# A change to a kernel

A Trainium2 kernel in Tile for eight cores. Each change is traced through the code before it is run; then its result is given, and at the end why.

## The inputs

From the reference program:

~~~python
kernel_name = 'mk_perceiver_d1_seqx_r2_40a6de'
~~~

The reference program's inputs, by name, type and shape, before any split over the cores:

~~~text
x: bfloat16 [4, 128, 512]
ctx_1024: bfloat16 [4, 2048, 512]
L0_xattn_Wq: bfloat16 [512, 512]
L0_xattn_bq: bfloat16 [512]
L0_xattn_Wk: bfloat16 [512, 512]
L0_xattn_bk: bfloat16 [512]
L0_xattn_Wv: bfloat16 [512, 512]
L0_xattn_bv: bfloat16 [512]
L0_xattn_Wo: bfloat16 [512, 512]
L0_xattn_bo: bfloat16 [512]
L0_attn_Wq: bfloat16 [512, 512]
L0_attn_Wk: bfloat16 [512, 512]
L0_attn_Wv: bfloat16 [512, 512]
L0_attn_Eq: bfloat16 [129, 32]
L0_attn_Ek: bfloat16 [129, 32]
L0_attn_Ev: bfloat16 [129, 32]
L0_ffn_Wq: bfloat16 [512, 512]
L0_ffn_bq: bfloat16 [512]
L0_ffn_Wk: bfloat16 [512, 512]
L0_ffn_bk: bfloat16 [512]
L0_ffn_Wv: bfloat16 [512, 512]
L0_ffn_bv: bfloat16 [512]
L0_ffn_Wp: bfloat16 [512, 512]
L0_ffn_bp: bfloat16 [512]
L0_ffn_Wr: bfloat16 [15, 512]
L0_ffn_br: bfloat16 [15]
L0_ffn_Ws: bfloat16 [2, 512]
L0_ffn_bs: bfloat16 [2]
L0_ffn_temperature: bfloat16 [16, 1, 1]
L0_ffn_query_embedding: bfloat16 [16, 1, 32]
~~~

## The kernel

This version passes the check below. Parts that the changes do not touch are left out, as marked.

~~~python
import math
import concourse.bass as bass
import concourse.tile as tile
from concourse import mybir
from concourse.kernels.custom_comms.mesh import tile_mesh_allgather_device
BF = mybir.dt.bfloat16
F32 = mybir.dt.float32
ALU = mybir.AluOpType
ACT = mybir.ActivationFunctionType
AX = mybir.AxisListType
GROUPS = [list(range(8))]
BAD_BELOW = 32768.0
SC = 1.0 / math.sqrt(32.0)
def input_shard_spec():
    return {
        "x": (("core_a", "core_b"), None, None),
        "ctx_1024": (None, ("core_a", "core_b", "hbm"), None),
        "L0_attn_Wq": (None, "hbm"),
        "L0_attn_Wk": (None, "hbm"),
        "L0_attn_Wv": (None, "hbm"),
    }
def kernel(tc, ins, outs):
    nc = tc.nc
    PE, DVE, SA, PO, SP = nc.tensor, nc.vector, nc.scalar, nc.gpsimd, nc.sync
# ... lines 25 to 29 left out
    def alltoall(cc, sem, dst, src):
        cc.remote_dma_broadcast_einops(dst[:], src[:].rearrange("p b h g q -> p (b h) (g q)"), remote_sem=sem,
                                       rearrange="R p S f -> S p R f")
        cc.wait_inc(sem, 16, acquire=[dst[:]])
    with tc.sbuf_pool(name="const", bufs=1) as cp, \
# ... lines 35 to 38 left out
        class Late:
            after = None
            def dma_start(self, **kw):
                d = nc.sync.dma_start(**kw)
                tc.add_manual_dep(d.ins, self.after, mybir.DependencyInfo(mybir.DependencyClass.Sync,
                                                                          mybir.DependencyReason.SCHED_ONLY))
                return d
        LT = Late()
        def load_w(name, cols=512, eng=SP):
            t = cp.tile([128, 4, cols], BF, name=name + "_sb")
            eng.dma_start(out=t[:], in_=ins[name].rearrange("(c p) n -> p c n", p=128))
            return t
        def load_bc(name, n, parts=128, eng=SP):
            t = cp.tile([parts, n], BF, name=name + "_bc")
            eng.dma_start(out=t[:], in_=ins[name].rearrange("(o n) -> o n", o=1).to_broadcast([parts, n]))
            return t
        def load_pp(name, eng=SP):
            t = cp.tile([128, 4], BF, name=name + "_pp")
            with nc.allow_non_contiguous_dma(reason="bias"):
                eng.dma_start(out=t[:], in_=ins[name].rearrange("(c p) -> p c", p=128))
            return t
        xb_sb = cp.tile([128, 512], BF, name="xb_sb")
        SP.dma_start(out=xb_sb[:], in_=xf_d)
        nc.scalar.preload_act_table_set("natural_log_exp_and_others")
        ctx_sb = s1.tile([128, 8, 512], BF, name="ctx_sb")
# ... lines 64 to 66 left out
        wk_x = cp.tile([128, 4, 512], BF, name="wk_x")
# ... lines 68 to 74 left out
        bk_x = cp.tile([128, 4], F32, name="bk_xf")
        zer = cp.tile([128, 512], BF, name="zer")
        DVE.memset(zer[:], 0.0)
        repl = cp.tile([128, 4, 4, 32], BF, name="repl")
        qb = cp.tile([128, 4, 2, 32, 4], BF, name="qb")
        kb = cp.tile([128, 4, 2, 32, 4], BF, name="kb")
        onb = cp.tile([128, 4], BF, name="onb")
        v2 = cp.tile([128, 8, 33], BF, name="v2")
        v3 = cp.tile([128, 16, 33], BF, name="v3")
        idh = cp.tile([128, 64], BF, name="idh")
        blk = cp.tile([128, 128], BF, name="blk")
        qz = cp.tile([128, 4, 2, 128], BF, name="qz")
        epst = cp.tile([128, 1], F32, name="epst")
        PO.memset(epst[:], 1e-5)
        ident = cp.tile([128, 128], BF, name="ident")
# ... lines 90 to 93 left out
        selk = cp.tile([128, 256], BF, name="selk")
        selk1 = cp.tile([1, 256], BF, name="selk1")
        selq = cp.tile([128, 256], BF, name="selq")
        selq1 = cp.tile([1, 256], BF, name="selq1")
# ... lines 98 to 121 left out
        ev_d = nc.dram_tensor("ev_ext", [256, 32], BF)
        evt = cp.tile([128, 128, 32], BF, name="evt")
        ones1 = cp.tile([1, 128], BF, name="ones1")
        PO.memset(ones1[:], 1.0)
        def layernorm(dst, src, n, eng=DVE):
            st = dp.tile([128, 6], F32, name="ln_st")
            mv = dp.tile([128, 2], F32, name="ln_mv")
            rs = dp.tile([128, 1], F32, name="ln_rs")
            DVE.bn_stats(out=st[:n], in_=src)
            DVE.bn_aggr(out=mv[:n], in_=st[:n])
            SA.activation(out=rs[:n], in_=mv[:n, 1:2], func=ACT.Ln, bias=epst[:n])
            SA.activation(out=rs[:n], in_=rs[:n], func=ACT.Exp, scale=-0.5)
            DVE.tensor_scalar(out=dst, in0=src, scalar1=mv[:n, 0:1], scalar2=rs[:n], op0=ALU.subtract, op1=ALU.mult)
        def inv_std(mv):
            rs = dp.tile([128, 1], F32, name="ln_rs")
            dg = dp.tile([128, 128], BF, name="ln_dg")
            SA.activation(out=rs[:], in_=mv[:, 1:2], func=ACT.Ln, bias=epst[:])
            SA.activation(out=rs[:], in_=rs[:], func=ACT.Exp, scale=-0.5)
            SA.activation(out=dg[:], in_=ident[:], func=ACT.Copy, scale=rs[:])
            return dg
        def transpose_scaled(pool, names, xc, dg, dst):
            pts = [pool.tile([128, 2, 128], F32, name=n) for n in names]
            for c in range(4):
                PE.matmul(pts[c // 2][:, c % 2, :], lhsT=xc[:, c * 128:(c + 1) * 128], rhs=dg[:], start=c % 2 == 0,
                          stop=True, skip_group_check=True)
            DVE.tensor_copy(out=dst[:, 0:2, :], in_=pts[0][:])
            SA.copy(out=dst[:, 2:4, :], in_=pts[1][:])
        osb = [cp.tile([128, 4, 2, 4, 64], BF, name="osb%d" % k) for k in range(2)]
        orx = [cp.tile([128, 8, 256], BF, name="orx%d" % k) for k in range(2)]
        evn = [0]
        def evac(out, in_):
            evn[0] += 1
            if evn[0] % 2:
                SA.copy(out=out, in_=in_)
            else:
                DVE.tensor_copy(out=out, in_=in_)
        with tc.psum_pool(name="ps1", bufs=3) as pp, tc.psum_pool(name="ps1s", bufs=2) as sp_, \
                tc.psum_pool(name="ps1d", bufs=1) as dpp:
            wm = pp.tile([128, 512], F32, name="pa")
            for j in range(8):
                PE.matmul(wm[:], lhsT=zer[:, 0:128], rhs=zer[:], start=True, stop=True)
            ctxT = s1.tile([128, 4, 8, 128], BF, name="ctxT")
            def ctx_transpose(t):
                if t in (2, 3):
                    pt = sp_.tile([128, 16, 128], BF, name="s")[:, 0:4]
                else:
                    pt = pp.tile([128, 4, 128], BF, name="pa")
                for c in range(4):
                    PE.transpose(out=pt[:, c, :], in_=ctx_sb[:, t, c * 128:(c + 1) * 128], identity=ident[:])
                (SA.copy if t in (0, 2, 5, 7) else DVE.tensor_copy)(out=ctxT[:, :, t, :], in_=pt[:, :, :])
            xn = s1.tile([128, 512], BF, name="xn")
            layernorm(xn[:], xb_sb[:], 128)
            for t in range(4):
                ctx_transpose(t)
            xnT = s1.tile([128, 4, 64], BF, name="xnT")
            pt = pp.tile([128, 4, 64], F32, name="pa")
            for c in range(4):
                PE.matmul(pt[:, c, :], lhsT=xn[:, c * 128:(c + 1) * 128], rhs=idh[:], start=c == 0, stop=True,
                          skip_group_check=True)
            DVE.tensor_copy(out=xnT[:], in_=pt[:])
            SA.copy(out=bk_x[:], in_=bk_xb[:])
            kT = s1.tile([128, 4, 8, 128], BF, name="kT")
            def kproj(kc, m):
                ps = pp.tile([128, 512], F32, name="pa")
                for c in range(4):
                    PE.matmul(ps[:], lhsT=wk_x[:, c, m * 128:(m + 1) * 128],
                              rhs=ctxT[:, c, kc * 4:(kc + 1) * 4, :], start=c == 0, stop=c == 3)
                dst = kT[:, m, kc * 4:(kc + 1) * 4, :].rearrange("p b k -> p (b k)")
                if (m == 0 and kc == 0) or m % 2 and (kc or m == 1):
                    SA.activation(out=dst, in_=ps[:], func=ACT.Identity, bias=bk_x[:, m:m + 1], scale=1.0)
                else:
                    DVE.tensor_scalar(out=dst, in0=ps[:], scalar1=bk_x[:, m:m + 1], scalar2=None, op0=ALU.add)
            kproj(0, 0)
            ps = pp.tile([128, 4, 64], F32, name="pa")
# ... lines 196 to 200 left out
            qT = s1.tile([128, 4, 64], BF, name="qT")
            qdone = DVE.tensor_add(out=qT[:], in0=ps[:], in1=bq_x[:].unsqueeze(2).to_broadcast([128, 4, 64]))
            qall = cp.tile([128, 8, 256], BF, name="qall")
# ... lines 204 to 206 left out
            ekq = cp.tile([128, 64], BF, name="ekq")
            ekq1 = cp.tile([1, 64], BF, name="ekq1")
# ... lines 209 to 214 left out
            ev = cp.tile([128, 32], BF, name="ev")
            ev1 = cp.tile([1, 32], BF, name="ev1")
# ... lines 217 to 225 left out
            bk_fb = cp.tile([128, 4], BF, name="bk_fb")
            qe = cp.tile([128, 4], BF, name="qe")
            temp = cp.tile([128, 4], BF, name="temp")
# ... lines 229 to 236 left out
            brs = cp.tile([1, 17], BF, name="brs")
            LT.dma_start(out=brs[:, 0:15], in_=ins["L0_ffn_br"].rearrange("(o n) -> o n", o=1))
            LT.dma_start(out=brs[:, 15:17], in_=ins["L0_ffn_bs"].rearrange("(o n) -> o n", o=1))
            wrs = cp.tile([17, 512], BF, name="wrs")
            LT.dma_start(out=wrs[0:15, :], in_=ins["L0_ffn_Wr"][:, :])
            LT.dma_start(out=wrs[15:17, :], in_=ins["L0_ffn_Ws"][:, :])
            v = s1.tile([128, 8, 512], BF, name="v")
            def vproj(t):
                ps = pp.tile([128, 512], F32, name="pa")
                for c in range(4):
                    PE.matmul(ps[:], lhsT=ctxT[:, c, t, :], rhs=wv_x[:, c, :], start=c == 0, stop=c == 3)
                DVE.tensor_add(out=v[:, t, :], in0=ps[:], in1=bv_x[:])
            Eall = s1.tile([128, 4 * 4096 + 512], BF, name="Eall")
            E = [Eall[:, u * 4096:(u + 1) * 4096].rearrange("p (t i m b q) -> p t i m b q", t=4, i=2, m=2, b=4)
# ... lines 251 to 253 left out
            def scores(i):
# ... lines 255 to 257 left out
                s = sp_.tile([128, 2, 2, 4, 64], F32, name="s")
# ... lines 259 to 261 left out
                if i < 14:
                    eh = dp.tile([128, 512], BF, name="eh%d" % (i % 2))
# ... lines 264 to 266 left out
            def quarter(i):
                if i >= 14:
                    eh = dp.tile([128, 512], BF, name="eh%d" % (i % 2))
                    DVE.tensor_add(out=eh[:], in0=et[i][:, 0:512], in1=et[i][:, 512:1024])
                    et[i] = eh
                eg = dp.tile([128, 256], BF, name="eg")
                DVE.tensor_add(out=eg[:], in0=et[i][:, 0:256], in1=et[i][:, 256:512])
                et[i] = eg
            def density(i):
                u, t = divmod(i, 4)
                n = 4
                if t == 0:
                    dens[u] = dpp.tile([128, 64], F32, name="den_ps")
                for j in range(n):
                    PE.matmul(dens[u][:], lhsT=ident[:], rhs=et[i][:, j * 64:(j + 1) * 64],
                              start=(t == 0 and j == 0), stop=(t == 3 and j == n - 1))
                if t == 3 and u < 3:
                    norm(u)
            ones_need = cp.tile([1, 1], F32, name="ones_need")
            PO.memset(ones_need[:], BAD_BELOW)
            onesc = cp.tile([128, 1], F32, name="onesc")
            PO.memset(onesc[:], 1.0)
            okf = cp.tile([128, 4, 64], F32, name="okf")
            def score_mm(s, u, t):
                qh, kc = divmod(u, 2)
                mp, ip = divmod(t, 2)
                for mm in range(2):
                    m = mp * 2 + mm
                    for b in range(4):
                        for j in range(2):
                            r = 32 * (ip * 2 + j)
                            PE.matmul(s[:, j, mm, b, :], lhsT=kT[r:r + 32, m, kc * 4 + b, :],
                                      rhs=qall[r:r + 32, b * 2 + qh, m * 64:(m + 1) * 64],
                                      start=(mm == 0 and b == 0), stop=True, skip_group_check=True)
            def flags(u, rb):
                f = okf[:, u, :]
                if u == 3:
                    DVE.tensor_scalar(out=f, in0=rb[:, 0, :], scalar1=1e-30, scalar2=None, op0=ALU.is_ge)
                    DVE.scalar_tensor_tensor(out=f, in0=rb[:, 0, :], scalar=1e25, in1=f, op0=ALU.is_le, op1=ALU.mult)
                    return
                lo = dp.tile([128, 64], F32, name="flo")
                PO.tensor_scalar(out=lo[:], in0=rb[:, 0, :], scalar1=1e-30, scalar2=None, op0=ALU.is_ge)
                PO.tensor_scalar(out=f, in0=rb[:, 0, :], scalar1=1e25, scalar2=None, op0=ALU.is_le)
                PO.tensor_mul(out=f, in0=f, in1=lo[:])
            def verdict():
                fc = pp.tile([1, 256], F32, name="pa")
                PE.matmul(fc[:], lhsT=onesc[:], rhs=okf[:].rearrange("p k q -> p (k q)"), start=True, stop=True)
                return fc
            def decide(fc):
                cnt = cp.tile([1, 1], F32, name="cnt")
                bad = cp.tile([1, 1], mybir.dt.int32, name="bad")
                junk = cp.tile([1, 256], F32, name="junk")
                SA.activation(out=junk[:], in_=fc[:], func=ACT.Identity, accum_out=cnt[:])
                SA.activation(out=bad[:], in_=cnt[:], func=ACT.Relu, scale=-1.0, bias=ones_need[0:1, :])
                return bad
            def guard(bad):
                reg = nc.values_load(bad[0:1, 0:1], min_val=0, max_val=2 ** 31 - 1)
                with tc.If(reg != 0, preferred_fallthrough_block=False):
                    safe()
            sf = s1.tile([128, 4, 64], F32, name="sf")
            qm = s1.tile([128, 4, 64], BF, name="qm")
            mxs = s1.tile([128, 4, 64], F32, name="mxs")
            dsm = s1.tile([128, 4, 64], F32, name="dsm")
            red = s1.tile([128, 64], F32, name="red")
            def safe():
                kTf = kT[:].rearrange("p m t k -> p (m t k)")
                qf = qall[:].rearrange("p r f -> p (r f)")
                vf = v[:].rearrange("p t n -> p (t n)")
                of = osb[0][:].rearrange("p b h g q -> p (b h g q)")
                pf = [pos[bp][:].rearrange("p b m q -> p (b m q)") for bp in range(2)]
                mf = mxs[:].rearrange("p k q -> p (k q)")
                df = dsm[:].rearrange("p k q -> p (k q)")
                def heads(off):
                    return Eall[:, bass.ds(off, 2048)].rearrange("p (i y) -> p i y", i=4)[:, :, 0:64]
                def four(n):
                    qh, kc, m, b = n // 32, (n // 16) % 2, (n // 4) % 4, n % 4
                    for i in range(4):
                        r = slice(32 * i, 32 * i + 32)
                        DVE.tensor_copy(out=qm[r, i, :], in_=qf[r, bass.ds(b * 512 + m * 64 + qh * 256, 64)])
                    PE.matmul(s[:].rearrange("p i q -> p (i q)"),
                              lhsT=kTf[:, bass.ds(m * 1024 + kc * 512 + b * 128, 128)],
                              rhs=qm[:].rearrange("p i q -> p (i q)"), start=True, stop=True)
                s = pp.tile([128, 4, 64], F32, name="pa")
                DVE.memset(mxs[:], -3e38)
                DVE.memset(dsm[:], 0.0)
                DVE.memset(qm[:], 0.0)
                with tc.For_i(0, 64) as n:
                    mx = mf[:, bass.ds((n // 16) * 64, 64)]
                    four(n)
                    DVE.tensor_reduce(out=red[:], in_=s[:].rearrange("p i q -> p q i"), axis=AX.X, op=ALU.max)
                    DVE.tensor_max(out=mx, in0=mx, in1=red[:])
                with tc.For_i(0, 64) as n:
                    mx = mf[:, bass.ds((n // 16) * 64, 64)]
                    dn = df[:, bass.ds((n // 16) * 64, 64)]
                    off = (n // 16) * 4096 + ((n // 8) % 2) * 2048 + ((n // 4) % 2) * 256 + (n % 4) * 64
                    four(n)
                    DVE.tensor_sub(out=sf[:], in0=s[:], in1=mx.unsqueeze(1).to_broadcast([128, 4, 64]))
                    SA.activation(out=sf[:], in_=sf[:], func=ACT.Exp, scale=SC)
                    DVE.tensor_copy(out=heads(off), in_=sf[:])
                    DVE.tensor_reduce(out=red[:], in_=sf[:].rearrange("p i q -> p q i"), axis=AX.X, op=ALU.add)
                    DVE.tensor_add(out=dn, in0=dn, in1=red[:])
                DVE.reciprocal(out=dsm[:], in_=dsm[:])
                for u in range(4):
                    e = Eall[:, u * 4096:(u + 1) * 4096].rearrange("p (n q) -> p n q", q=64)
                    DVE.tensor_mul(out=e, in0=e, in1=dsm[:, u:u + 1, :].to_broadcast([128, 64, 64]))
                with tc.For_i(0, 16) as n:
                    m, b = n // 4, n % 4
                    po = s
                    for kc in range(2):
                        PE.matmul(po[:], lhsT=vf[:, bass.ds(b * 512 + m * 128 + kc * 2048, 128)],
                                  rhs=heads((m // 2) * 2048 + (m % 2) * 256 + b * 64 + kc * 4096),
                                  start=kc == 0, stop=kc == 1)
                    for i in range(4):
                        r = slice(32 * i, 32 * i + 32)
                        SA.copy(out=of[r, bass.ds(b * 512 + m * 64, 64)], in_=po[r, i, :])
                DVE.tensor_copy(out=osb[0][:, :, 1], in_=osb[0][:, :, 0])
                with tc.For_i(0, 8) as n:
                    m, b = n // 2, n % 2
                    for bp in range(2):
                        PE.matmul(s[:], lhsT=vf[:, bass.ds(b * 512 + m * 128 + bp * 1024, 128)],
                                  rhs=heads((m // 2) * 2048 + (m % 2) * 256 + b * 64 + bp * 128 + 8192),
                                  start=True, stop=True)
                        for i in range(4):
                            r = slice(32 * i, 32 * i + 32)
                            SA.copy(out=pf[bp][r, bass.ds(b * 256 + m * 64, 64)], in_=s[r, i, :])
            def norm(u):
                rb = dp.tile([128, 1, 64], BF, name="rb%d" % (u % 2))
                with nc.allow_low_precision(reason="attention weights are bf16"):
                    DVE.reciprocal(out=rb[:, 0, :], in_=dens[u][:])
                flags(u, rb)
                for t in range(4):
                    muls.append((E[u][:, t].rearrange("p i m b q -> p (i m b) q"), rb))
            muls = []
            def mul(n, eng=DVE, at=0):
                for _ in range(n):
                    e, rb = muls.pop(at)
                    eng.tensor_mul(out=e, in0=e, in1=rb[:].to_broadcast([128, 16, 64]))
            pos = {}
            def pv(qh, g, kcs):
                if kcs[0] == 0:
                    pos[g] = pp.tile([128, 2, 4, 64], F32, name="pa")
                po = pos[g]
                for kc in kcs:
                    for o in range(2):
                        for n in range(4):
                            b, m = (g * 2 + o, n) if qh else (n, g * 2 + o)
                            for i in range(4):
                                h = m * 4 + i
                                PE.matmul(po[32 * i:32 * i + 32, o, n, :],
                                          lhsT=v[:, kc * 4 + b, h * 32:h * 32 + 32],
                                          rhs=E[qh * 2 + kc][:, m // 2 * 2 + i // 2, i % 2, m % 2, b, :],
                                          start=(kc == 0 and o == 0 and n == 0), stop=True, skip_group_check=True)
                if kcs[-1] and not qh:
                    SA.copy(out=osb[0][:, :, 0, g * 2:g * 2 + 2].rearrange("p b m q -> p m b q"), in_=po[:])
            def pv_out(bp):
                dst = osb[1][:, bp * 2:bp * 2 + 2, 0]
                (DVE.tensor_copy if bp else SA.copy)(out=dst, in_=pos[bp][:])
            def twin(qh, bp):
                src, dst = (osb[qh][:, bp * 2:bp * 2 + 2, h] for h in range(2))
                (DVE.tensor_copy if qh and bp else SA.copy)(out=dst, in_=src)
            wfT = {n: cp.tile([128, 4, 512], BF, name="wfT_" + n) for n in "qkvp"}
            wrsT = cp.tile([128, 4, 17], BF, name="wrsT")
            def wprep(n, c, act=None, pool=None, name="pa"):
                pt = pool.tile([128, 512] if name != "s" else [128, 2048], BF, name=name)[:, 0:512]
                for o in range(4):
                    PE.transpose(out=pt[:, o * 128:(o + 1) * 128], in_=wf[n][:, o, c * 128:(c + 1) * 128],
                                 identity=ident[:])
                if act == "later":
                    return lambda: SA.copy(out=wfT[n][:, c, :], in_=pt)
                if act:
                    SA.copy(out=wfT[n][:, c, :], in_=pt)
                elif act is False:
                    DVE.tensor_copy(out=wfT[n][:, c, :], in_=pt)
                else:
                    evac(wfT[n][:, c, :], pt)
            csc = cp.tile([128, 4], F32, name="csc")
            bk_f = cp.tile([128, 4], F32, name="bk_f")
            def softplus():
                sp0 = cp.tile([128, 4], F32, name="sp0")
                sp1 = cp.tile([128, 4], F32, name="sp1")
                SA.activation(out=sp0[:], in_=temp[:], func=ACT.Abs)
                SA.activation(out=sp1[:], in_=sp0[:], func=ACT.Exp, scale=-1.0)
                SA.activation(out=sp0[:], in_=sp1[:], func=ACT.Ln, bias=1.0)
                DVE.scalar_tensor_tensor(out=sp1[:], in0=temp[:], scalar=0.0, in1=sp0[:], op0=ALU.max, op1=ALU.add)
                DVE.tensor_scalar(out=csc[:], in0=sp1[:], scalar1=SC, scalar2=None, op0=ALU.mult)
                DVE.tensor_mul(out=bk_f[:], in0=bk_fb[:], in1=csc[:])
            def wrprep(pp):
                pt = pp.tile([128, 4, 32], BF, name="p_c")
                for c in range(4):
                    PE.transpose(out=pt[:, c, 0:17], in_=wrs[:, c * 128:(c + 1) * 128], identity=ident[0:17, 0:17])
                SA.copy(out=wrsT[:], in_=pt[:, :, 0:17])
            tabs = cp.tile([128, 3, 256], BF, name="tabs")
            tab0 = cp.tile([32, 3, 256], BF, name="tab0")
            eqr = cp.tile([32, 256], BF, name="eqr")
            tab_d = nc.dram_tensor("tab_d", [3, 32, 256], BF)
            post = cp.tile([128, 128], BF, name="post")
            def tables(pp):
                both = pp.tile([128, 2, 512], F32, name="s")
                pe_, pq_ = both[0:64, 0, 0:256], both[0:32, 1, 0:256]
                PE.matmul(pe_, lhsT=ekq[:], rhs=selk[:], start=True, stop=False)
                PE.matmul(pe_, lhsT=ekq1[:], rhs=selk1[:], start=False, stop=True)
                PE.matmul(pq_, lhsT=ekq[:, 32:64], rhs=selq[:], start=True, stop=False)
                PE.matmul(pq_, lhsT=ekq1[:, 32:64], rhs=selq1[:], start=False, stop=True)
                SA.copy(out=tab0[:, 0, :], in_=both[0:32, 0, 0:256])
                SA.copy(out=eqr[:], in_=both[32:64, 0, 0:256])
                SA.copy(out=tab0[:, 1, :], in_=pq_)
                DVE.tensor_mul(out=tab0[:, 2, :], in0=eqr[:], in1=tab0[:, 0, :])
                SP.dma_start(out=tab_d.rearrange("t d y -> d t y"), in_=tab0[:])
                for a in range(4):
                    SP.dma_start(out=tabs[32 * a:32 * a + 32, :, 3:256],
                                 in_=bass.AP(tab_d[:, :, :].tensor, a, [[256, 32], [8192, 3], [1, 253]]))
            def value_table(pp):
                pv_ = pp.tile([128, 2, 32], F32, name="p_l1")
                for j in range(2):
                    PE.matmul(pv_[:, j, :], lhsT=selk[:, j * 128:(j + 1) * 128], rhs=ev[:], start=j == 0, stop=False,
                              skip_group_check=True)
                    PE.matmul(pv_[:, j, :], lhsT=selk1[:, j * 128:(j + 1) * 128], rhs=ev1[:], start=False, stop=True,
                              skip_group_check=True)
                def out():
                    evx = cp.tile([128, 2, 32], BF, name="evx")
                    SA.copy(out=evx[:], in_=pv_[:])
                    SP.dma_start(out=ev_d.rearrange("(j p) d -> p j d", p=128), in_=evx[:])
                    SP.dma_start(out=evt[:].rearrange("p l d -> p (l d)"),
                                 in_=bass.AP(ev_d[:, :].tensor, 0, [[32, 128], [1, 4096]]))
                return out
            for m in range(1, 4):
                kproj(0, m)
            with tc.collective(replica_groups=GROUPS, shared_outs=[o[:] for o in orx], sems=2) as cc:
                fill = {0: [lambda t=t: ctx_transpose(t) for t in range(4, 8)],
                        1: [lambda: kproj(1, 0), lambda: kproj(1, 1)], 2: [lambda: kproj(1, 2), lambda: kproj(1, 3)]}
                for t in range(4):
                    fill[3 + t] = [lambda t=t: vproj(2 * t), lambda t=t: vproj(2 * t + 1)]
                fill[7] = [lambda: pv(0, 0, (0, 1)), lambda: pv(0, 1, (0, 1))]
                for p in range(8):
                    scores(2 * p)
                    scores(2 * p + 1)
                    if p < 7 and p > 0:
                        quarter(2 * p - 2)
                        quarter(2 * p - 1)
                    for j, f in enumerate(fill[p]):
                        if p >= 3 and p < 7 and j == 0:
                            mul(1)
                        f()
                        if p < 7 and p > 0 and j == 0:
                            density(2 * p - 2)
                            density(2 * p - 1)
                    if p >= 3 and p < 7:
                        mul(1)
                mul(1, PO, 1)
                for i in range(12, 15):
                    quarter(i)
                quarter(15)
                mul(1)
                for i in range(12, 16):
                    density(i)
                norm(3)
                mul(1, PO, 2)
                wprep("q", 0, True, pp, "pa")
                twin(0, 0)
                twin(0, 1)
                wm = sp_.tile([128, 2, 512], F32, name="s")
                for j in range(3):
                    PE.matmul(wm[:, 0], lhsT=zer[:, 0:128], rhs=zer[:], start=True, stop=True)
                fc = verdict()
                mul(2)
                bad = decide(fc)
                pv(1, 0, (0,))
                pv(1, 1, (0,))
                mul(3)
                wprep("q", 1, True, sp_, "s")
                wprep("q", 2, True, sp_, "s")
                guard(bad)
                alltoall(cc, cc.sems[0], orx[0], osb[0])
                wm = pp.tile([128, 512], F32, name="pa")
                PE.matmul(wm[:], lhsT=zer[:, 0:128], rhs=zer[:], start=True, stop=True)
                pv(1, 0, (1,))
                pv(1, 1, (1,))
                pv_out(0)
                pv_out(1)
                twin(1, 0)
                twin(1, 1)
                tables(sp_)
                for j in range(4):
                    PE.matmul(wm[:], lhsT=zer[:, 0:128], rhs=zer[:], start=True, stop=True)
                alltoall(cc, cc.sems[1], orx[1], osb[1])
        s1_cm.__exit__(None, None, None)
        wp_cm = tc.sbuf_pool(name="work", bufs=1)
        wp = wp_cm.__enter__()
        x1 = wp.tile([128, 512], F32, name="x1")
        aout = wp.tile([128, 256], BF, name="aout")
        with tc.psum_pool(name="ps2", bufs=1) as pp:
            x1p = pp.tile([128, 512], F32, name="p_c")
            PE.matmul(x1p[:], lhsT=ident[:], rhs=xb_sb[:], start=True, stop=False)
            PE.matmul(x1p[:], lhsT=ones1[:], rhs=bo_x[0:1, :], start=False, stop=False)
            oT = wp.tile([128, 4, 128], BF, name="oT")
            osum = [pp.tile([128, 4, 64], F32, name=n) for n in ("p_a", "p_b")]
            def add_heads(qh):
                for r in range(8):
                    PE.matmul(osum[qh][:].rearrange("p g q -> p (g q)"), lhsT=ident[:], rhs=orx[qh][:, r, :],
                              start=r == 0, stop=r == 7)
                DVE.tensor_copy(out=oT[:, :, qh * 64:(qh + 1) * 64], in_=osum[qh][:])
            softplus()
            add_heads(0)
            add_heads(1)
            wprep("k", 0, True, pp, "p_l1")
            wprep("k", 1, True, pp, "p_r0")
            for c in range(4):
                PE.matmul(x1p[:], lhsT=oT[:, c, :], rhs=wo_x[:, c, :], start=False, stop=c == 3)
            x1c = wp.tile([128, 512], BF, name="x1c")
            st = wp.tile([128, 6], F32, name="st1")
            mv = wp.tile([128, 2], F32, name="mv1")
            DVE.bn_stats(out=st[:], in_=x1p[:])
            DVE.bn_aggr(out=mv[:], in_=st[:])
            wprep("k", 2, True, pp, "p_r1")
            dg = inv_std(mv)
            DVE.tensor_scalar(out=x1c[:], in0=x1p[:], scalar1=mv[:, 0:1], scalar2=None, op0=ALU.subtract)
            k3 = wprep("k", 3, "later", pp, "p_r0")
            vt = value_table(pp)
            wm = pp.tile([128, 512], F32, name="p_r1")
            for j in range(3):
                PE.matmul(wm[:], lhsT=zer[:, 0:128], rhs=zer[:], start=True, stop=True)
            x1T = wp.tile([128, 4, 128], BF, name="x1T")
            transpose_scaled(pp, ("p_a", "p_l0"), x1c, dg, x1T)
            vt()
            k3()
            for j in range(2):
                PE.matmul(wm[:], lhsT=zer[:, 0:128], rhs=zer[:], start=True, stop=True)
            qn = wp.tile([128, 2, 128], BF, name="qn")
            kn = wp.tile([128, 2, 128], BF, name="kn")
            for (w, dst, nm) in ((wq_a, qn, "p_b"), (wk_a, kn, "p_w")):
                ps = pp.tile([128, 2, 128], F32, name=nm)
                for m in range(2):
                    for c in range(4):
                        PE.matmul(ps[:, m, :], lhsT=w[:, c, m * 128:(m + 1) * 128], rhs=x1T[:, c, :],
                                  start=(m == 0 and c == 0), stop=c == 3, skip_group_check=True)
                if dst is qn:
                    DVE.tensor_copy(out=dst[:], in_=ps[:])
                else:
                    SA.copy(out=dst[:], in_=ps[:])
            for i in range(4):
                r = slice(32 * i, 32 * i + 32)
                PO.tensor_copy(out=qz[r, i], in_=qn[r])
            for (src, dst, nm) in ((qn, qb, "p_r"), (kn, kb, "p_l")):
                ps = [pp.tile([128, 2, 2, 128], F32, name=nm + "%d" % j) for j in range(2)]
                for i in range(4):
                    PE.matmul(ps[i // 2][:, i % 2].rearrange("p m l -> p (m l)"), lhsT=repl[:, i].rearrange("p g d -> p (g d)"),
                              rhs=src[:].rearrange("p m l -> p (m l)"), start=i % 2 == 0, stop=True, skip_group_check=True)
                for g in range(4):
                    r = slice(32 * g, 32 * g + 32)
                    for j in range(2):
                        o = dst[r, 3 - g, j].rearrange("p n h -> p h n")
                        i_ = ps[j][r].rearrange("p i m (n g) -> p (i m) n g", g=4)[:, :, :, 3 - g]
                        (SA.copy if j else DVE.tensor_copy)(out=o, in_=i_)
            pp_ = pp.tile([128, 128], F32, name="p_a")
            for n in range(32):
                PE.matmul(pp_[:, 4 * n:4 * n + 4], lhsT=tabs[:, 2, 127 - 4 * n:255 - 4 * n], rhs=onb[:], start=n == 0,
                          stop=True, skip_group_check=True)
            DVE.tensor_copy(out=post[:], in_=pp_[:])
            lg = [pp.tile([128, 128, 4], F32, name=n) for n in ("p_b", "p_w")]
            for k in range(2):
                for h in range(4):
                    PE.matmul(lg[k][:, :, h], lhsT=qz[:, (4 * k + h) // 2, h % 2, :], rhs=kn[:, h % 2, :],
                              start=h == 0, stop=False, skip_group_check=True)
            rk_ps = [pp.tile([128, 64, 8], F32, name="p_r%d" % j) for j in range(2)]
            for n in range(32):
                l = 4 * (n % 16)
                PE.matmul(rk_ps[n // 16][:, l:l + 4, :], lhsT=tabs[:, 0, 127 - 4 * n:255 - 4 * n], rhs=qb[:, :, :, n, :],
                          start=n % 16 == 0, stop=True, skip_group_check=True)
            for k in range(2):
                PE.matmul(lg[k][:], lhsT=post[:], rhs=ident[:].unsqueeze(2).to_broadcast([128, 128, 4]),
                          start=False, stop=False, skip_group_check=True)
            rk = [wp.tile([128, 8, 64], BF, name="rk%d" % j) for j in range(2)]
            for j in range(2):
                (SA.copy if j else DVE.tensor_copy)(out=rk[j][:], in_=rk_ps[j][:].rearrange("m l h -> m h l"))
            SA.copy(out=x1[:], in_=x1p[:])
            nmx = [wp.tile([128, 4], F32, name="nmx%d" % k) for k in range(2)]
            P2 = wp.tile([128, 8, 128], BF, name="P2")
            PT = wp.tile([128, 8, 128], BF, name="PT")
            for k in range(2):
                for n in range(32):
                    PE.matmul(lg[k][:, 4 * n:4 * n + 4, :], lhsT=tabs[:, 1, 127 - 4 * n:255 - 4 * n], rhs=kb[:, :, k, n, :],
                              start=False, stop=False, skip_group_check=True)
                for h in range(4):
                    for j in range(2):
                        PE.matmul(lg[k][64 * j:64 * j + 64, :, h], lhsT=rk[j][:, 4 * k + h, :], rhs=ident[:],
                                  start=False, stop=True, skip_group_check=True)
                DVE.tensor_reduce(out=nmx[k][:], in_=lg[k][:].rearrange("l m h -> l h m"), axis=AX.X, op=ALU.max)
                DVE.tensor_scalar(out=nmx[k][:], in0=nmx[k][:], scalar1=-SC, scalar2=None, op0=ALU.mult)
            vps = pp.tile([128, 256], F32, name="p_a")
            for c in range(4):
                PE.matmul(vps[:], lhsT=x1T[:, c, :], rhs=wv_a[:, c, :], start=c == 0, stop=c == 3)
            DVE.tensor_copy(out=v2[:, :, 0:32], in_=vps[:].rearrange("p (h d) -> p h d", h=8))
            for c, nm in ((2, "p_r0"), (3, "p_r1")):
                wprep("v", c, False, pp, nm)
            ptp = [pp.tile([128, 4, 128], BF, name=n) for n in ("p_l0", "p_l1")]
            for k in range(2):
                for h in range(4):
                    SA.activation(out=P2[:, 4 * k + h, :], in_=lg[k][:, :, h], func=ACT.Exp,
                                  bias=nmx[k][:, h:h + 1], scale=SC)
                    PE.transpose(out=ptp[k][:, h, :], in_=P2[:, 4 * k + h, :], identity=ident[:])
                DVE.tensor_copy(out=PT[:, 4 * k:4 * k + 4, :], in_=ptp[k][:])
            rv_ps = [pp.tile([128, 16, 4, 8], F32, name="p_r%d" % j) for j in range(2)]
            for n in range(32):
                PE.matmul(rv_ps[n // 16][:, n % 16].rearrange("p g h -> p h g"),
                          lhsT=evt[:, 124 - 4 * n:128 - 4 * n, :].rearrange("m l d -> m (l d)"),
                          rhs=PT[:, :, 4 * n:4 * n + 4], start=n % 16 == 0, stop=True, skip_group_check=True)
            av = pp.tile([128, 8, 33], F32, name="p_a")
            for i in range(4):
                for m in range(2):
                    PE.matmul(av[:, m * 4 + i, :], lhsT=PT[:, i * 2 + m, :], rhs=v2[:, m * 4 + i, :],
                              start=(i == 0 and m == 0), stop=False, skip_group_check=True)
            wm = pp.tile([128, 512], F32, name="p_b")
            for j in range(3):
                PE.matmul(wm[:], lhsT=zer[:, 0:128], rhs=zer[:], start=True, stop=True)
            rv = [wp.tile([32, 8, 16, 4], BF, name="rv%d" % j) for j in range(2)]
            for j in range(2):
                for g in range(4):
                    o = rv[j][:, :, :, g]
                    i_ = rv_ps[j][96 - 32 * g:128 - 32 * g, :, g, :].rearrange("d n h -> d h n")
                    if j:
                        SA.copy(out=o, in_=i_)
                    else:
                        DVE.tensor_copy(out=o, in_=i_)
            for i in range(4):
                for m in range(2):
                    for j in range(2):
                        PE.matmul(av[64 * j:64 * j + 64, m * 4 + i, 0:32],
                                  lhsT=rv[j][:, i * 2 + m].rearrange("d n g -> d (n g)"), rhs=ident[0:32, 0:32],
                                  start=False, stop=True, skip_group_check=True)
            for j in range(4):
                PE.matmul(wm[:], lhsT=zer[:, 0:128], rhs=zer[:], start=True, stop=True)
            rss = wp.tile([128, 8], F32, name="rss")
            DVE.reciprocal(out=rss[:], in_=av[:, :, 32])
            DVE.tensor_mul(out=aout[:].rearrange("p (h d) -> p h d", h=8), in0=av[:, :, 0:32],
                           in1=rss[:].unsqueeze(2).to_broadcast([128, 8, 32]))
        aall = wp.tile([128, 8, 256], BF, name="aall")
        tile_mesh_allgather_device(tc, aall[:], aout[:], "R p f -> S p R f", replica_groups=GROUPS)
        x2 = wp.tile([128, 512], F32, name="x2")
        x2b = wp.tile([128, 512], BF, name="x2b")
        fin = wp.tile([128, 256], BF, name="fin")
        off = half * 64
        with tc.psum_pool(name="ps3", bufs=1) as pp:
            st2 = wp.tile([128, 2, 6], F32, name="st2")
# ... lines 710 to 712 left out
            for k, (n, c) in enumerate((("q", 3), ("v", 0), ("v", 1), ("p", 0), ("p", 1), ("p", 2), ("p", 3))):
                wprep(n, c, k % 2 == 0, pp, ("p_s0", "p_s1", "p_s2", "p_s3", "p_b", "p_a", "p_d")[k])
            wrprep(pp)
            wm = pp.tile([128, 512], F32, name="p_c")
            for j in range(6):
                PE.matmul(wm[:], lhsT=zer[:, 0:128], rhs=zer[:], start=True, stop=True)
            DVE.tensor_add(out=x2[:, oth], in0=aall[:, bass.ds(bidx * 2 + 1 - half, 1), :].rearrange("p r f -> p (r f)"),
                           in1=x1[:, oth])
            DVE.bn_stats(out=st2[:, 1, :], in_=x2[:, oth])
            mv = wp.tile([128, 2], F32, name="mv3")
            DVE.bn_aggr(out=mv[:], in_=st2[:])
            dg = inv_std(mv)
            x2c = wp.tile([128, 512], BF, name="x2c")
            DVE.tensor_scalar(out=x2c[:], in0=x2[:], scalar1=mv[:, 0:1], scalar2=None, op0=ALU.subtract)
            PO.tensor_copy(out=x2b[:], in_=x2[:])
            x2T = wp.tile([128, 4, 128], BF, name="x2T")
            transpose_scaled(pp, ("p_a", "p_d"), x2c, dg, x2T)
            qp = pp.tile([128, 4, 64], F32, name="p_b")
# ... lines 731 to 737 left out
            sq = wp.tile([128, 256], BF, name="sq")
            SA.activation(out=sq[:], in_=qp[:].rearrange("p m l -> p (m l)"), func=ACT.Square)
            kp = [pp.tile([128, 2, 128], F32, name=n) for n in ("p_c", "p_s0")]
            ssq = pp.tile([128, 256], F32, name="p_a")
# ... lines 742 to 747 left out
            nrm = wp.tile([128, 256], F32, name="nrm")
            SA.activation(out=nrm[:], in_=ssq[:], func=ACT.Ln)
            SA.activation(out=nrm[:], in_=nrm[:], func=ACT.Exp, scale=-0.5)
            k3T = wp.tile([128, 4, 128], BF, name="k3T")
# ... lines 752 to 757 left out
            q3 = wp.tile([128, 4, 64], F32, name="q3")
            DVE.tensor_mul(out=q3[:].rearrange("p m l -> p (m l)"), in0=qp[:].rearrange("p m l -> p (m l)"), in1=nrm[:])
            q3T = wp.tile([128, 4, 64], BF, name="q3T")
            DVE.tensor_add(out=q3T[:], in0=q3[:], in1=qe[:].unsqueeze(2).to_broadcast([128, 4, 64]))
            vp = pp.tile([128, 512], F32, name="p_d")
# ... lines 763 to 765 left out
            sc3 = [pp.tile([128, 2, 128], F32, name="p_s%d" % i) for i in range(4)]
# ... lines 767 to 773 left out
            xo = pp.tile([128, 256], F32, name="p_a")
# ... lines 775 to 780 left out
            nm3 = wp.tile([128, 4, 2], F32, name="nm3")
            P3 = wp.tile([128, 4, 2, 128], BF, name="P3")
            ptp = [pp.tile([128, 4, 128], BF, name=n) for n in ("p_b", "p_c")]
# ... lines 784 to 790 left out
            PT3 = wp.tile([128, 8, 128], BF, name="PT3")
            DVE.tensor_copy(out=PT3[:, 0:4, :], in_=ptp[0][:])
            xres = wp.tile([128, 256], F32, name="xres")
            DVE.tensor_copy(out=xres[:], in_=xo[:])
            DVE.tensor_copy(out=PT3[:, 4:8, :], in_=ptp[1][:])
            av = pp.tile([128, 8, 33], F32, name="p_a")
# ... lines 797 to 802 left out
            rs3 = wp.tile([128, 8], F32, name="rs3")
            DVE.reciprocal(out=rs3[:], in_=av[:, :, 32])
            hn = wp.tile([128, 2, 128], BF, name="hn")
            DVE.tensor_mul(out=hn[:].rearrange("p j (i d) -> p (j i) d", i=4), in0=av[:, :, 0:32],
                           in1=rs3[:].unsqueeze(2).to_broadcast([128, 8, 32]))
            pt = pp.tile([128, 2, 128], BF, name="p_s0")
            for j in range(2):
                PE.transpose(out=pt[:, j, :], in_=hn[:, j, :], identity=ident[:])
            hT = wp.tile([128, 2, 128], BF, name="hT")
            DVE.tensor_copy(out=hT[:], in_=pt[:])
            gp = pp.tile([128, 17], F32, name="p_s1")
            op = pp.tile([128, 256], F32, name="p_s2")
# ... lines 815 to 827 left out
            gm = wp.tile([128, 2], F32, name="gm")
            gs = wp.tile([128, 2], F32, name="gs")
            ge = wp.tile([128, 17], F32, name="ge")
# ... lines 831 to 835 left out
            t8 = wp.tile([128, 8], F32, name="t8")
            DVE.max(out=t8[:], in_=ge[:, 0:15])
            DVE.tensor_reduce(out=gs[:, 1:2], in_=ge[:, 15:17], axis=AX.X, op=ALU.add)
            gr = wp.tile([128, 2], F32, name="gr")
            DVE.reciprocal(out=gr[:], in_=gs[:])
            t3 = wp.tile([128, 1], F32, name="t3")
            DVE.tensor_reduce(out=t3[:], in_=t8[:, 0:3], axis=AX.X, op=ALU.add)
            sw = wp.tile([128, 2], F32, name="sw")
            DVE.tensor_scalar(out=sw[:], in0=ge[:, 15:17], scalar1=gr[:, 1:2], scalar2=math.sqrt(2.0), op0=ALU.mult,
                              op1=ALU.mult)
            rt = wp.tile([128, 1], F32, name="rt")
            DVE.scalar_tensor_tensor(out=rt[:], in0=t3[:], scalar=gr[:, 0:1], in1=sw[:, 1:2], op0=ALU.mult, op1=ALU.mult)
            DVE.tensor_scalar(out=rt[:], in0=rt[:], scalar1=6.0 / math.sqrt(2.0), scalar2=None, op0=ALU.mult)
            g_ = wp.tile([128, 1], F32, name="g_")
            DVE.scalar_tensor_tensor(out=g_[:], in0=sw[:, 0:1], scalar=sw[:, 0:1], in1=rt[:], op0=ALU.mult, op1=ALU.add)
            DVE.scalar_tensor_tensor(out=fin[:], in0=op[:], scalar=g_[:], in1=xres[:], op0=ALU.mult, op1=ALU.add)
        fall = wp.tile([128, 8, 256], BF, name="fall")
# ... lines 853 to 855 left out
        SA.dma_start(out=ov[:, :, 256:512], in_=fall[64:128])
        wp_cm.__exit__(None, None, None)
~~~

## The check

Each version is built for the chip and then run in the instruction-level simulator with its race detector on. The run must end, and the outputs must be finite and agree with the reference within bounds. A version can fail by a data race, a semaphore race, a deadlock, NaN or inf, wrong values, a read of memory that it has not written, or a refusal by the build. The simulator fills memory that was never written with NaN and refuses most reads of bytes that still belong to an earlier tile. Tile gives a tile its slot at its first write; tiles of one tag take their slots in the order in which the code first writes them, while other ready work may be reordered; a deadlock over slots is found when the kernel is built.

## Change 1, to the kernel above

~~~diff
--- before.py
+++ after.py
@@ -426,8 +426,9 @@
                 (DVE.tensor_copy if qh and bp else SA.copy)(out=dst, in_=src)
             wfT = {n: cp.tile([128, 4, 512], BF, name="wfT_" + n) for n in "qkvp"}
             wrsT = cp.tile([128, 4, 17], BF, name="wrsT")
-            def wprep(n, c, act=None, pool=None, name="pa"):
-                pt = pool.tile([128, 512] if name != "s" else [128, 2048], BF, name=name)[:, 0:512]
+            def wprep(n, c, act=None, pool=None, name="pa", pt=None):
+                if pt is None:
+                    pt = pool.tile([128, 512], BF, name=name)[:]
                 for o in range(4):
                     PE.transpose(out=pt[:, o * 128:(o + 1) * 128], in_=wf[n][:, o, c * 128:(c + 1) * 128],
                                  identity=ident[:])
@@ -533,12 +534,15 @@
                 pv(1, 0, (0,))
                 pv(1, 1, (0,))
                 mul(3)
-                wprep("q", 1, True, sp_, "s")
-                wprep("q", 2, True, sp_, "s")
+                pair = sp_.tile([128, 2, 1024], BF, name="s")
+                for k in range(2):
+                    wprep("q", 1 + k, True, pt=pair[:, k, 0:512])
+                wm = sp_.tile([128, 2, 512], F32, name="s")
+                for j in range(2):
+                    PE.matmul(wm[:, 0], lhsT=zer[:, 0:128], rhs=zer[:], start=True, stop=True)
                 guard(bad)
                 alltoall(cc, cc.sems[0], orx[0], osb[0])
-                wm = pp.tile([128, 512], F32, name="pa")
-                PE.matmul(wm[:], lhsT=zer[:, 0:128], rhs=zer[:], start=True, stop=True)
+                PE.matmul(wm[:, 0], lhsT=zer[:, 0:128], rhs=zer[:], start=True, stop=True)
                 pv(1, 0, (1,))
                 pv(1, 1, (1,))
                 pv_out(0)
@@ -547,7 +551,7 @@
                 twin(1, 1)
                 tables(sp_)
                 for j in range(4):
-                    PE.matmul(wm[:], lhsT=zer[:, 0:128], rhs=zer[:], start=True, stop=True)
+                    PE.matmul(wm[:, 0], lhsT=zer[:, 0:128], rhs=zer[:], start=True, stop=True)
                 alltoall(cc, cc.sems[1], orx[1], osb[1])
         s1_cm.__exit__(None, None, None)
         wp_cm = tc.sbuf_pool(name="work", bufs=1)
~~~

### Trace

1. The diff, hunk by hunk.
 - `wprep` gains `pt=None`. It allocates `pool.tile([128, 512], BF, name=name)[:]` only when no destination is passed, and the special size for name "s" goes away.
 - The two calls with `sp_, "s"` become one tile `pair` [128, 2, 1024] BF of tag "s", with views `pair[:, k, 0:512]`.
 - A new `wm` [128, 2, 512] F32 of tag "s" gets two warm-up matmuls before `guard(bad)`.
 - The `wm` of tag "pa" after the first `alltoall` is removed, and its matmul now writes `wm[:, 0]`.
 - The four matmuls after `tables(sp_)` also write `wm[:, 0]`.
 - No semaphore, DMA or SBUF tile is altered.

2. Callers of `wprep`. Which calls depended on the removed "s" size? The printed calls with a pool use "pa", "p_l1", "p_r0", "p_r1", "p_s0" to "p_s3", "p_b", "p_a" and "p_d". For these the old expression gave a [128, 512] BF tile sliced `[:, 0:512]`, and the new one gives the same tile with `[:]`, so the view is unchanged. The only "s" callers were q1 and q2, and both now pass `pt`. With `pt` given, `pool=None` is never dereferenced. The "later" lambda still captures a [128, 512] view.

3. Bytes and banks of `pair`. One slot of tag "s" holds `s` [128, 2, 2, 4, 64] F32, which is 1024 × 4 = 4096 bytes, or two banks. `pair` is 2 × 1024 × 2 = 4096 bytes, and `wm` is 2 × 512 × 4 = 4096 bytes. The tag does not grow. The pools stay at 3 × 1 ("pa") + 2 × 2 ("s") + 1 ("den_ps") = 8 banks.
 - k=0 uses bytes 0 to 1023 of the slot, in its first bank. k=1 starts at 1024 × 2 = 2048 and ends at 3071, in the second bank.
 - In each k, `o` runs 0 to 3. The columns are 0:128, 128:256, 256:384 and 384:512, so all 512 are written before `SA.copy(out=wfT[n][:, c, :], in_=pt)` reads them. The halves 512:1024 are never written and never read.

4. Could the ScalarE copy of k=0 collide with the transposes of k=1? The Trainium skill's PSUM page says two engines on one bank and quadrant at once raise a collision, and that different banks run clean. Here the copy reads the first bank while TensorE writes the second. Within k=0, the copy reads exactly the bytes the transposes wrote, so Tile orders it after them. The suspicion closes on the offset 2048.

5. Legality of the transposes. Output is BF, input is `wf[n]` BF, identity is `ident` BF. Each output is a unit-step run of 128 elements starting at a multiple of 256 bytes, so the pairs of 2-byte elements are aligned words. The source is `wf["q"][:, o, c * 128:...]` with c = 1 and 2, the same indices and the same place in the code as before. Nothing new is read earlier than it was.

6. Slot order of tag "s". The first writes in code order are scores(14), scores(15), the three-matmul `wm`, `pair`, the new `wm`, then `both` in `tables`. The allocating body of `scores` is partly left out, but its tile line is printed.
 - Call the slots S0 and S1. scores(14) takes S0 and scores(15) takes S1.
 - The first `wm` takes S0 after the readers of scores(14). `pair` takes S1 after the readers of scores(15).
 - The new `wm` takes S0 after the three matmuls of the old one. Nothing reads the old one, so its release depends on TensorE alone.
 - `both` takes S1 after the two ScalarE copies of `pair`.

7. Is there a cycle, since the new `wm` stays live past `tables`? Its last accesses are the four matmuls after `tables(sp_)`, so S0 is held across `both`. `both` needs only one slot, and S1 is freed by the copies of q1 and q2, which precede `guard` in the code and depend on nothing after it. No later tile of tag "s" is requested in this pool. With two slots and two live tiles, the build finds no cycle. Had a third "s" tile been requested before those four matmuls, it would have waited on code behind it; none is.

8. Tag "pa" around the guard. Before the guard, `pos[0]` and `pos[1]` hold two of three slots until `pv_out`. Inside the guard, `safe()` requests `s = pp.tile([128, 4, 64], F32, name="pa")`. The third slot must be free: `fc` is last read by `SA.activation(out=junk[:], in_=fc[:], ...)` in `decide`, ahead of the guard. The removed `wm` used to be the next "pa" tile after the guard; now no "pa" tile follows it. Pressure falls, and no wait went with the removed tile except its own slot release.

9. Does a tile that lives across the `tc.If` matter? The new `wm` is written twice before, once after the `alltoall`, and four times after `tables`. Inside the If, `safe()` writes the "pa" tile, SBUF tiles and `pos`, never `wm`. Its slot S0 is not handed out inside the block, because the only PSUM allocation there is tag "pa". The closure `safe` has its own local `s` and does not read the name `wm`.

10. The warm-up matmuls. `wm[:, 0]` is [128, 512] F32, exactly one bank, with `lhsT=zer[:, 0:128]` and `rhs=zer[:]`; `zer` is set by `DVE.memset(zer[:], 0.0)` at the start. All carry `start=True, stop=True`, so each overwrites its bank and clears only that bank's bits. `both` lives in the other slot: its groups at `both[0:64, 0, ...]` and `both[0:32, 1, ...]` are in S1's two banks. Could a warm-up clear an open group of `pos`? Those banks belong to tag "pa", so no. Successive writes to `wm` are on TensorE alone from the same row tile, and the PSUM page states that matmuls complete in program order.

11. Reads of `wm`. No engine reads it, so the unwritten `wm[:, 1]` cannot bring NaN anywhere. On pool exit, the "ps2" tiles reuse these banks. The last accessors of S0 are TensorE matmuls that wait for nothing from "ps2", so the release is met.

12. Names and loop variables. `for k in range(2)` rebinds `k` in the body of `kernel`. The printed closures that run later (`pv`, `pv_out`, `twin`, `tables`, `wprep`, `value_table` and others) do not read `k` from outside, and later loops over `k` set it first. `pair` shadows nothing printed.

13. Collective ordering. `alltoall(cc, cc.sems[0], orx[0], osb[0])` and the one on `cc.sems[1]` keep their operands and their `wait_inc(sem, 16, ...)`. The producers of `osb` are untouched, so no count moves.

14. Weighing. No fault was found. The riskiest new access is the long-lived `wm` of tag "s" beside `both`; the line that closes it is `SA.copy(out=wfT[n][:, c, :], in_=pt)`, which frees the slot of `pair` for `both` before `tables` needs it. The values of `wfT["q"]` are those of before. The forecast is a pass, with a small remainder for the parts left out.

Verdict before the run: it passes the check (chance of passing: 95 in 100).

### Result

The version passed the check.

## Why change 1 passed

A near version deadlocked:

~~~text
concourse.bass_interp.DeadlockException: Deadlock detected!
Tile pa_1174 (needed by I-1173, BassTileConditionalBlock from kernel.py::324) is waiting for a slot of tag 'pa' (without tag= or offset=, a tile's tag is its name) of pool 'ps1' (bufs=3); all of that tag's slots are held by pa_1075, pa_1108, pa_1156.
If the tiles on a line above must be live at the same time, raise bufs= for their tag or give some of them another tag.
Core 0, ins I-1265, InstRemoteDMABroadcastHostgenTriggerAnt from kernel.py::31 deadlocked waiting for instruction I-1240, InstTensorCopy from kernel.py::381 to complete in instruction I-1265
[cut]
~~~

From that version to this one:

~~~diff
--- before.py
+++ after.py
@@ -427,6 +427,7 @@
             wfT = {n: cp.tile([128, 4, 512], BF, name="wfT_" + n) for n in "qkvp"}
             wrsT = cp.tile([128, 4, 17], BF, name="wrsT")
-            def wprep(n, c, act=None, pool=None, name="pa"):
-                pt = pool.tile([128, 512] if name != "s" else [128, 2048], BF, name=name)[:, 0:512]
+            def wprep(n, c, act=None, pool=None, name="pa", pt=None):
+                if pt is None:
+                    pt = pool.tile([128, 512], BF, name=name)[:]
                 for o in range(4):
                     PE.transpose(out=pt[:, o * 128:(o + 1) * 128], in_=wf[n][:, o, c * 128:(c + 1) * 128],
@@ -534,12 +535,13 @@
                 pv(1, 1, (0,))
                 mul(3)
-                wprep("q", 1, True, sp_, "s")
-                wprep("q", 2, True, sp_, "s")
-                wm = pp.tile([128, 512], F32, name="pa")
+                pair = sp_.tile([128, 2, 1024], BF, name="s")
+                for k in range(2):
+                    wprep("q", 1 + k, True, pt=pair[:, k, 0:512])
+                wm = sp_.tile([128, 2, 512], F32, name="s")
                 for j in range(2):
-                    PE.matmul(wm[:], lhsT=zer[:, 0:128], rhs=zer[:], start=True, stop=True)
+                    PE.matmul(wm[:, 0], lhsT=zer[:, 0:128], rhs=zer[:], start=True, stop=True)
                 guard(bad)
                 alltoall(cc, cc.sems[0], orx[0], osb[0])
-                PE.matmul(wm[:], lhsT=zer[:, 0:128], rhs=zer[:], start=True, stop=True)
+                PE.matmul(wm[:, 0], lhsT=zer[:, 0:128], rhs=zer[:], start=True, stop=True)
                 pv(1, 0, (1,))
                 pv(1, 1, (1,))
@@ -550,5 +552,5 @@
                 tables(sp_)
                 for j in range(4):
-                    PE.matmul(wm[:], lhsT=zer[:, 0:128], rhs=zer[:], start=True, stop=True)
+                    PE.matmul(wm[:, 0], lhsT=zer[:, 0:128], rhs=zer[:], start=True, stop=True)
                 alltoall(cc, cc.sems[1], orx[1], osb[1])
         s1_cm.__exit__(None, None, None)
~~~

The change could most easily have broken at the slots of tag "pa" around `guard(bad)`. That tag has `bufs=3`. `pos[0]` and `pos[1]` hold two slots from `pv(1, 0, (0,))` and `pv(1, 1, (0,))` until `pv_out`, after the guard. Inside the guard, `safe()` asks for `s = pp.tile([128, 4, 64], F32, name="pa")`, so the third slot must be free there.

The new warm-up tile is first written before the guard and last written after `tables(sp_)`. The line that keeps it harmless is `wm = sp_.tile([128, 2, 512], F32, name="s")`: it takes a slot of tag "s", which `safe()` never requests.

The near version had `wm = pp.tile([128, 512], F32, name="pa")` at that place. Its message says a "pa" tile needed by the conditional block finds all three slots held; the holders are `pos[0]`, `pos[1]` and that `wm`. The numbers fit: 1075 to 1108 is one tile and the 32 matmuls of a `pv` call, and 1108 to 1156 is one tile, 32 matmuls, the three of `mul(3)` and six for each `wprep`. Each is released only by code behind the block, so the block waits for ever. The rule comes from the message and the code: a slot held across the If cannot serve a tile allocated inside it.

On "s", `pair` is freed by its two ScalarE copies ahead of the guard, so `both` in `tables` has the second slot while `wm` keeps the first.

The trace in hindsight. The forecast was right. Step 8 decided it: it counted two "pa" slots held by `pos`, the third needed by `safe()`, and `fc` released in `decide`. Step 7 closed the other side, the long-lived `wm` beside `both` on two "s" slots.

Step 14 names `wm` beside `both` as the riskiest place; the near run shows the tighter place was tag "pa" at the guard, which step 8 had counted.

Step 9 says the code inside the If never writes `wm` and that its slot is not handed out there; the result agrees.

Steps 6 and 7 rest in part on the left-out body of `scores`, as step 6 says.

One aside in step 7 is too strong: a third "s" tile requested between `tables(sp_)` and the four matmuls need not wait on code behind it, because the copies in `tables` free the slot of `both`. The verdict does not rest on it. The pass settles the doubt over slots when built; it does not settle bank collisions on a chip, where step 4 rests on the PSUM page (not run).

To carry over. When a PSUM tile's life is stretched across a `tc.If`, count the slots of its tag that are held over the block and check that enough remain for the tiles of that tag allocated anywhere inside the block, as one had to for `s` here.
